# A change to a kernel

A Trainium2 kernel in Tile. Each change is traced through the code before it is run; then its result is given, and at the end why.

## The inputs

The reference program's inputs, by name, type and shape:

~~~text
x: float32 [16, 1024, 128]
adj: float32 [16, 1024, 1024]
nodemask: int32 [16, 1024]
L0_gnn_Wv: float32 [128, 128]
L0_gnn_bv: float32 [128]
L0_gnn_Wk: float32 [128, 128]
L0_gnn_bk: float32 [128]
L0_gnn_Wq: float32 [128, 128]
L0_gnn_bq: float32 [128]
L0_gnn_Wo: float32 [128, 128]
L0_gnn_bo: float32 [128]
L1_gnn_Wr1: float32 [128, 128]
L1_gnn_Wx1: float32 [128, 128]
L1_gnn_b1: float32 [128]
L1_gnn_g1: float32 [128]
L1_gnn_be1: float32 [128]
L1_gnn_Wr2: float32 [128, 128]
L1_gnn_Wx2: float32 [128, 128]
L1_gnn_b2: float32 [128]
L1_gnn_g2: float32 [128]
L1_gnn_be2: float32 [128]
L1_gnn_Wr3: float32 [128, 128]
L1_gnn_Wx3: float32 [128, 128]
L1_gnn_b3: float32 [128]
L1_gnn_g3: float32 [128]
L1_gnn_be3: float32 [128]
L1_gnn_Wl: float32 [384, 128]
L1_gnn_bl: float32 [128]
~~~

## The kernel

This version passes the check below. Parts that the changes do not touch are left out, as marked.

~~~python
from contextlib import ExitStack
import concourse.bass as bass
import concourse.tile as tile
from concourse import mybir
from concourse._compat import with_exitstack
F32 = mybir.dt.float32
BF = mybir.dt.bfloat16
H16 = mybir.dt.float16
I32 = mybir.dt.int32
AF = mybir.ActivationFunctionType
OP = mybir.AluOpType
AX = mybir.AxisListType
P = 128
B, N, D = 16, 1024, 128
NB = N // P
# ... lines 16 to 18 left out
PSUM = bass.MemoryType.PSUM
T = 10
C1 = 256
S = P + C1
ITER = 7
AB = 2
ST = 3
ONE_K = 2.0 ** 40
ZERO_K = 2.0 ** 126
ROUND = 2.0 ** 23
BIG = 4096.0
XW = D + 1
def _advance(gen, n=1):
    for _ in range(n):
        if next(gen, gen) is gen:
            return False
    return True
class Dilation:
    def __init__(self, ctx, tc, adj, accT, ones):
# ... lines 38 to 44 stand in the diff
        def const(name, shape, dtype=F32):
            return own.tile(shape, dtype, name=name, bufs=1)
        jp = const("d_jp", [P, P], I32)
        nc.gpsimd.iota(jp, pattern=[[1, P]], base=0, channel_multiplier=-1)
        self.identf, self.identb, self.identh = (const(f"d_id{i}", [P, P], t) for i, t in enumerate((F32, BF, H16)))
        for t in (self.identf, self.identb, self.identh):
            nc.vector.tensor_scalar(t, jp, 0.0, None, op0=OP.is_equal)
        self.up = const("d_up", [P, P], BF)
        nc.vector.tensor_scalar(self.up, jp, 0.0, None, op0=OP.is_gt)
        self.after = const("d_after", [P, P], BF)
        nc.vector.tensor_scalar(self.after, jp, 0.0, None, op0=OP.is_lt)
        nc.vector.scalar_tensor_tensor(self.after, self.identb, BIG, self.after, op0=OP.mult, op1=OP.add)
        self.onesb = const("d_ones", [P, P], BF)
        nc.vector.memset(self.onesb, 1.0)
        self.onesf = const("d_onesf", [P, P])
# ... lines 60 to 64 left out
        ii = const("d_ii", [P, S], I32)
        nc.gpsimd.iota(ii, pattern=[[1, S]], base=1, channel_multiplier=0)
        self.iota = const("d_iota", [P, S], H16)
        nc.vector.tensor_copy(self.iota, ii)
        mi = const("d_mi", [P, NB], I32)
        nc.gpsimd.iota(mi, pattern=[[P, NB]], base=0, channel_multiplier=1)
# ... lines 71 to 90 left out
        self.slot = const("slot", [P, B, NB], I32)
        self.A = {}
    def load(self, b):
        nc = self.nc
        ab = self.pool.tile([P, NB, N], BF, name="ab", bufs=AB)
        diag = bass.AP(tensor=ab.tensor, offset=ab.offset, ap=[list(ab.ap[0]), [N + P, NB], [1, P]])
        self.A[b] = ab, diag
        for k in range(NB):
            st = self.pool.tile([P, N], F32, name="st", bufs=ST)
            nc.sync.dma_start(st, self.adj[b, k * P:(k + 1) * P, :])
            nc.scalar.activation(ab[:, k, :], st, AF.Exp, bias=self.one_k, scale=ONE_K,
                                 accum_out=self.deg[:, b, k:k + 1])
            junk = self.pool.tile([P, N], BF, name="junk", bufs=1)
            nc.scalar.activation(junk, st, AF.Exp, scale=-ZERO_K, accum_out=self.zeros[:, b, k:k + 1])
            yield
        yield
    def mirror(self, b):
        nc = self.nc
        ab, diag = self.A[b]
        for k in range(NB):
            pt = self.psum.tile([P, NB, P], BF, name="pd")
# ... lines 112 to 120 stand in the diff
        nc.vector.scalar_tensor_tensor(junk, diag, 1.0, self.identb[:, None, :].to_broadcast([P, NB, P]),
                                       op0=OP.mult, op1=OP.mult, accum_out=self.loops[:, b:b + 1])
# ... lines 123 to 129 stand in the diff
        upper = self.pool.tile([P, NB, P], BF, name="du", bufs=1)
        nc.vector.tensor_tensor(upper, diag, self.up[:, None, :].to_broadcast([P, NB, P]), op=OP.mult)
        nc.vector.tensor_scalar(first[:, :, 0], deg, T + 0.5, None, op0=OP.is_lt)
        yield
        pf = self.psum.tile([P, NB, 2], F32, name="pd")
        for k in range(NB):
            for j in range(k):
                nc.tensor.matmul(pf[:, k, :], ab[:, j, k * P:(k + 1) * P], away[:, j, :], start=(j == 0), stop=False)
            nc.tensor.matmul(pf[:, k, :], upper[:, k, :], first[:, k, :], start=(k == 0), stop=True)
            nc.vector.scalar_tensor_tensor(away[:, k, 0:1], pf[:, k, 0:1], T + 0.5, deg[:, k:k + 1],
                                           op0=OP.add, op1=OP.is_gt)
            yield
        later = self.later[:, b % 2]
        nc.vector.scalar_tensor_tensor(later, pf[:, :, 1], -1.0, deg, op0=OP.mult, op1=OP.add)
        yield
    def sort(self, b0):
        nc = self.nc
        small = lambda name, shape, dtype=F32: self.pool.tile(shape, dtype, name=name)
        both = slice(b0, b0 + 2)
        away, later = self.away[b0 // 2 % 2], self.later
        kind = small("kind", [P, 2, 2, NB], BF)
        nc.vector.tensor_scalar(kind[:, :, 0, :], away[:, :, :, 0], -1.0, 1.0, op0=OP.mult, op1=OP.add)
        nc.vector.scalar_tensor_tensor(kind[:, :, 1, :], later, 1.5, away[:, :, :, 0], op0=OP.is_lt, op1=OP.mult)
        count = small("count", [P, 2, 2], BF)
        with nc.allow_low_precision("counts of up to 8"):
            nc.vector.tensor_reduce(count, kind, axis=AX.X, op=OP.add)
        pp = self.psum.tile([P, 5, 2, 2, NB], F32, name="pd")
        nc.tensor.matmul(pp[:, 0], self.up, kind, start=True, stop=False)
        for s in range(1, NB):
            nc.tensor.matmul(pp[:, 0, :, :, s:], self.onesb, kind[:, :, :, :NB - s], start=False, stop=(s == NB - 1))
        nc.tensor.matmul(pp[:, 1, :, :, 0], self.onesb, count, start=True, stop=True)
        yield
        size = self.sizes[:, both, :]
        nc.vector.tensor_copy(size, pp[:, 1, :, :, 0])
        rank = small("rank", [P, 2, 2, NB])
        nc.vector.tensor_copy(rank, pp[:, 0])
        core, second = (size[:, :, i:i + 1].to_broadcast([P, 2, NB]) for i in range(2))
        pos = small("pos", [P, 2, NB])
        tmp = small("tmp", [P, 2, NB])
        nc.vector.tensor_sub(pos, self.node[:, None, :].to_broadcast([P, 2, NB]), rank[:, :, 0, :])
        nc.vector.tensor_sub(pos, pos, rank[:, :, 1, :])
        nc.vector.tensor_add(pos, pos, core)
        nc.vector.scalar_tensor_tensor(tmp, pos, P - 0.5, second, op0=OP.is_gt, op1=OP.mult)
        nc.vector.tensor_add(pos, pos, tmp)
        yield
        base = small("base", [P, 2])
        nc.vector.tensor_scalar(base, size[:, :, 0], float(P), None, op0=OP.max)
        nc.vector.tensor_add(rank[:, :, 1, :], rank[:, :, 1, :], base[:, :, None].to_broadcast([P, 2, NB]))
        for i in range(2):
            nc.vector.tensor_sub(tmp, rank[:, :, i, :], pos)
            nc.vector.tensor_mul(tmp, tmp, kind[:, :, i, :])
            nc.vector.tensor_add(pos, pos, tmp)
        nc.vector.tensor_copy(self.slot[:, both, :], pos)
# ... lines 183 to 200 stand in the diff
        nc.vector.tensor_copy(used, pi[:, 1:2])
        rows = self.pool.tile([P, N], F32, name="st", bufs=ST)
        nc.gpsimd.indirect_dma_start(out=rows, out_offset=None, in_=self.adj.rearrange("b n m -> (b n) m"),
                                     in_offset=bass.IndirectOffsetOnAxis(ap=row[:, 0:1], axis=0))
        yield
        left = self.pool.tile([P, N], H16, name="left", bufs=1)
        nc.vector.tensor_tensor_scan(left[:, ::-1], rows[:, ::-1], rows[:, ::-1], 0.0, op0=OP.add, op1=OP.bypass)
        codes = self.pool.tile([P, N], H16, name="codes", bufs=1)
        nc.vector.scalar_tensor_tensor(codes, rows, 1023.0, left, op0=OP.mult, op1=OP.add)
        yield
        pt = self.psum.tile([P, NB, P], H16, name="pd")
        for k in range(NB):
            nc.tensor.transpose(pt[:, k, :], codes[:, k * P:(k + 1) * P], self.identh)
        turned = self.pool.tile([P, NB, P], H16, name="turned", bufs=1)
        nc.scalar.activation(turned, pt, AF.Copy)
        yield
        pq = self.psum.tile([P, S], F32, name="pd")
        for k in range(NB):
            nc.tensor.matmul(pq, turned[:, k, :], onehot[:, k, :], start=(k == 0), stop=(k == NB - 1))
        yield
        dg = self.pool.tile([P, P], BF, name="dg")
        nc.vector.scalar_tensor_tensor(dg, pq[:, :P], used, self.identf, op0=OP.mult, op1=OP.mult,
                                       accum_out=self.dcode[:, b:b + 1])
        nc.vector.tensor_scalar(self.own[:, b, :], dg, 512.0, None, op0=OP.is_gt)
        nc.vector.scalar_tensor_tensor(self.code[:, b, :P], pq[:, :P], used, self.up, op0=OP.mult, op1=OP.mult)
        nc.scalar.activation(self.code[:, b, P:], pq[:, P:], AF.Copy, scale=used)
        yield
    def solve(self, b0, b1):
        nc = self.nc
        G = b1 - b0
        small = lambda name, bufs=1: self.pool.tile([P, B], F32, name=name, bufs=bufs)[:, :G]
        base, even, big, skip, mid, theta, hit, half = (small(f"s{i}") for i in range(8))
        nc.vector.tensor_scalar(base, self.dcode[:, b0:b1], 0.5, -511.75, op0=OP.mult, op1=OP.add)
# ... lines 234 to 243 left out
        def live(b, cols, width):
            g = b - b0
# ... lines 246 to 248 left out
            nc.vector.tensor_scalar(m2, self.code[:, b, cols], 1.0, hit[:, g:g + 1], op0=OP.add, op1=OP.is_equal)
            nc.vector.tensor_sub(m1, m1, m2)
            return m1
        for it in range(ITER):
            thresholds(y)
            py = self.psum.tile([P, B], F32, name="pd")
            for b in range(b0, b1):
                m = live(b, slice(0, P), P)
                nc.tensor.matmul(py[:, b - b0:b - b0 + 1], m, self.half, start=True, stop=True)
# ... lines 258 to 263 left out
        nc.vector.tensor_tensor(self.moved[:, b0:b1], last, y, op=OP.not_equal)
# ... lines 265 to 268 left out
        nc.vector.tensor_scalar(u, self.dcode[:, b0:b1], -1023.0, None, op0=OP.add)
        nc.vector.tensor_scalar(um1, self.dcode[:, b0:b1], -1024.0, None, op0=OP.add)
        slots = self.pool.tile([P, 2], F32, name="slots", bufs=1)
# ... lines 272 to 274 left out
        for b in range(b0, b1):
            g = b - b0
            m = live(b, slice(0, S), S)
            po = self.psum.tile([P, 2 + 2 * P], F32, name="pd")
            for s in range(2):
                nc.tensor.matmul(po[:, s:s + 1], m[:, P + s * P:P + (s + 1) * P], self.half, start=True, stop=True)
            pl = po[:, 2:2 + P]
# ... lines 282 to 286 left out
            nc.vector.scalar_tensor_tensor(self.ones[:, b, :], po[:, :2], 0.25, valid, op0=OP.is_lt, op1=OP.mult)
            low, l2 = (self.pool.tile([P, P], BF, name=f"low{i}") for i in range(2))
            nc.vector.tensor_scalar(low, pl, um1[:, g:g + 1], thl[:, g:g + 1], op0=OP.add, op1=OP.is_gt)
            nc.vector.tensor_scalar(l2, pl, u[:, g:g + 1], htl[:, g:g + 1], op0=OP.add, op1=OP.is_equal)
            nc.vector.tensor_sub(low, low, l2)
            pa = po[:, 2 + P:]
# ... lines 293 to 300 left out
            nc.vector.reciprocal(rd[:, 1:2], rd[:, 0:1])
            nc.vector.tensor_scalar(acc, acc, rd[:, 1:2], None, op0=OP.mult)
            pt = self.psum.tile([P, P], F32, name="pd")
            nc.tensor.transpose(pt, acc, self.identf)
            nc.scalar.activation(self.accT[:, b, :], pt, AF.Copy)
            yield
    def verdict(self, nodemask, keep, recips):
# ... lines 308 to 317 left out
        nc.vector.tensor_reduce(good[:, 0:1], v, axis=AX.X, op=OP.min)
        w = wide()
        nc.vector.tensor_scalar(w, flat(self.odd), 0.5, None, op0=OP.is_lt)
        nc.vector.tensor_reduce(good[:, 1:2], w, axis=AX.X, op=OP.min)
        for i, (src, limit, op) in enumerate(((self.loops, NB - 0.5, OP.is_gt), (self.sizes[:, :, 0], P + 0.5, OP.is_lt),
# ... lines 323 to 325 left out
            nc.vector.tensor_reduce(good[:, 2 + i:3 + i], w[:, :B], axis=AX.X, op=OP.min)
        nm = self.pool.tile([P, P], I32, name="nm", bufs=1)
        nc.sync.dma_start(nm, nodemask.rearrange("b (k i) -> (b k) i", i=P))
        w = wide()
        nc.vector.tensor_scalar(w, nm, 0.0, None, op0=OP.not_equal)
        nc.vector.tensor_scalar(v, nm, 1.0, None, op0=OP.is_equal)
        nc.vector.tensor_mul(w, w, v)
        nc.vector.tensor_reduce(good[:, 6:7], w, axis=AX.X, op=OP.min)
        w = wide()
        nc.vector.tensor_scalar(w, flat(recips), 1e-37, None, op0=OP.is_gt)
        nc.vector.tensor_scalar(v, flat(recips), 2.0, None, op0=OP.is_lt)
        nc.vector.tensor_mul(w, w, v)
        nc.vector.tensor_reduce(good[:, 7:8], w, axis=AX.X, op=OP.min)
        nc.vector.tensor_reduce(good[:, 8:9], good[:, 0:8], axis=AX.X, op=OP.min)
        bad = self.pool.tile([P, 1], BF, name="bad", bufs=1)
        nc.vector.tensor_scalar(bad, good[:, 8:9], -1.0, 1.0, op0=OP.mult, op1=OP.add)
        pb = self.psum.tile([P, 1], F32, name="pd")
        nc.tensor.matmul(pb, self.onesb, bad, start=True, stop=True)
        flag = keep.tile([P, 1], I32, name="flag")
# ... lines 345 to 347 left out
def gnn_kernel(ctx: ExitStack, tc: tile.TileContext, a, out):
    nc = tc.nc
    with tc.tile_pool(name="verdict", bufs=1) as vp:
# ... lines 351 to 356 left out
def fast(ctx: ExitStack, tc: tile.TileContext, a, out, vp):
# ... lines 358 to 360 left out
    consts = ctx.enter_context(tc.tile_pool(name="consts", bufs=1))
# ... lines 362 to 364 left out
    jp = consts.tile([P, P], I32, name="jp")
    nc.gpsimd.iota(jp, pattern=[[1, P]], base=0, channel_multiplier=-1)
    identf = consts.tile([P, P], F32, name="identf")
    nc.vector.tensor_scalar(identf, jp, 0.0, None, op0=OP.is_equal)
# ... lines 369 to 409 left out
    with tc.tile_pool(name="three", bufs=2) as three:
# ... lines 411 to 414 left out
    def layernorm_T(xt, hn, hT, small, psum, tag, rstd):
        st = small.tile([P, NB, nc.vector.BN_STATS_DIM], F32, name="ln_st")
        mv = small.tile([P, NB, 2], F32, name="ln_mv")
        for k in range(NB):
            nc.vector.bn_stats(st[:, k, :], xt[:, k, :D])
# ... lines 420 to 424 left out
        for k in range(NB):
            nc.vector.tensor_scalar(hn[:, k, :], xt[:, k, :D], mv[:, k, 0:1], rs[:, k:k + 1],
# ... lines 427 to 429 left out
        for g in range(2):
            pt = psum.tile([P, 4, P], F32, name=tag)
            for k in range(4):
                nc.tensor.transpose(pt[:, k, :], hn[:, 4 * g + k, :], identf)
            yield
            nc.scalar.activation(hT[:, 512 * g:512 * g + 512], pt.rearrange("p a b -> p (a b)"), AF.Relu)
        yield
    def rstd_sqrt(var, small):
# ... lines 438 to 440 left out
        nc.vector.reciprocal(rs, sd)
        return rs
    def rstd_newton(var, small):
# ... lines 444 to 447 left out
        nt.tensor_scalar(y.bitcast(I32), ve.bitcast(I32), -0.5, float(0x5F3759DF), op0=OP.mult, op1=OP.add)
        for _ in range(3):
# ... lines 450 to 454 left out
    with ExitStack() as s1:
        dil = Dilation(s1, tc, adj, accT, kept)
        att = s1.enter_context(tc.tile_pool(name="att", bufs=2))
        aps = s1.enter_context(tc.tile_pool(name="aps", bufs=2, space=PSUM))
        recips = consts.tile([P, B, NB], F32, name="recips")
        X, Q, K, V = {}, {}, {}, {}
        def load_x(b):
            X[b] = att.tile([P, NB, XW], F32, name="xt", bufs=5)
            nc.sync.dma_start(X[b][:, :, :D], x_in[b].rearrange("(k p) d -> p k d", p=P))
            nc.vector.tensor_copy(X[b][:, :, D], dil.node)
        def project(b):
            xt = X[b]
            hn = att.tile([P, NB, D], F32, name="hn", bufs=1)
            hT = att.tile([P, N], F32, name="hT", bufs=1)
            yield from layernorm_T(xt, hn, hT, att, aps, "pm", rstd_newton)
            Q[b] = att.tile([P, N], F32, name="qT")
            K[b] = att.tile([P, N], F32, name="kT")
            vT = att.tile([P, N], F32, name="hn", bufs=1)
            V[b] = att.tile([P, NB, D + 1], F32, name="vw")
            nc.vector.memset(V[b][:, :, D], 1.0)
            for w, bias, o in ((wq, bq, Q[b]), (wk, bk, K[b]), (wv, bv, vT)):
                for g in range(2):
                    pp = aps.tile([P, 512], F32, name="pm")
                    nc.tensor.matmul(pp, w, hT[:, 512 * g:512 * g + 512], start=True, stop=True)
                    yield
                    nc.scalar.activation(o[:, 512 * g:512 * g + 512], pp, AF.Relu, bias=bias)
            for g in range(2):
                pp = aps.tile([P, 4, P], F32, name="pm")
                for k in range(4):
                    j = 4 * g + k
                    nc.tensor.matmul(pp[:, k, :], vT[:, j * P:(j + 1) * P], wo, start=True, stop=True)
                yield
                nc.vector.tensor_add(V[b][:, 4 * g:4 * g + 4, :D], pp, bo[:, None, :].to_broadcast([P, 4, P]))
            yield
        def scores(b, g, k):
            p = aps.tile([P, 512], F32, name="ps")
            c = slice(512 * g, 512 * g + 512)
            nc.tensor.matmul(p, K[b][:, k * P:(k + 1) * P], Q[b][:, c], start=True, stop=True)
            e = att.tile([P, 512], F32, name="e", bufs=16)
# ... lines 494 to 539 stand in the diff
            next(g)
            AB_[b] = dil.A[b][0]
            yield
            yield from g
        def drain(*gens):
            gens = list(gens)
            while gens:
                gens = [g for g in gens if _advance(g)]
        load_x(0)
# ... lines 549 to 569 stand in the diff
        work = s2.enter_context(tc.tile_pool(name="work", bufs=2))
        ps = s2.enter_context(tc.tile_pool(name="ps", bufs=2, space=PSUM))
        bufs = [big.tile([P, B, N], F32, name=f"h{i}") for i in range(2)]
        stats = big.tile([P, B * 2, nc.vector.BN_STATS_DIM], F32, name="stats")
        nodes = big.tile([P, B, NB], I32, name="nodes")
        def load_x2(b):
            xt = work.tile([P, NB, XW], F32, name="xt")
            nc.sync.dma_start(xt, x2_d[b].rearrange("(k p) d -> p k d", p=P))
            return xt
        def mix(k, b, hT):
            ph = ps.tile([P, 3, P], F32, name="ph")
            for s in range(3):
                nc.tensor.matmul(ph[:, s, :], hT[:, s * P:(s + 1) * P], wr[k], start=True, stop=True)
            hr = work.tile([P, 3, P], F32, name="hr")
            nc.scalar.activation(hr[:, 0, :], ph[:, 0, :], AF.Copy)
            for s in range(2):
                nc.scalar.activation(hr[:, s + 1, :], ph[:, s + 1, :], AF.Copy, scale=kept[:, b, s:s + 1])
            po = ps.tile([P, NB, P], F32, name="po")
            for g in range(2):
                nc.tensor.matmul(po[:, 4 * g:4 * g + 4, :].rearrange("p a b -> p (a b)"), ones3, bs[k],
                                 start=True, stop=False)
            for i in range(NB - 1, -1, -1):
                nc.tensor.matmul(po[:, i, :], hT[:, i * P:(i + 1) * P], wx[k], start=False, stop=(i == 4))
            nc.tensor.matmul(po[:, 0, :], accT[:, b, :], hr[:, 0, :], start=False, stop=False)
            for s in (1, 2):
                nc.tensor.matmul(po[:, s, :], identf, hr[:, s, :], start=False, stop=(s == 2))
            return po
        def normed(po):
            sq = work.tile([P, NB, P], F32, name="sq", bufs=1)
            for g in range(2):
                nc.scalar.activation(sq[:, 4 * g:4 * g + 4, :], po[:, 4 * g:4 * g + 4, :], AF.Square)
            n = work.tile([P, 4, NB], F32, name="nrm")
            nc.vector.tensor_reduce(n[:, 0], sq, axis=AX.X, op=OP.add)
            nc.vector.tensor_scalar(n[:, 1], n[:, 0], NORM_EPS2, None, op0=OP.max)
            nc.scalar.activation(n[:, 2], n[:, 1], AF.Sqrt)
            nc.vector.reciprocal(n[:, 3], n[:, 2])
            ob = work.tile([P, NB, P], F32, name="ob")
            for g in range(2):
                c = slice(4 * g, 4 * g + 4)
                nc.vector.tensor_mul(ob[:, c, :], po[:, c, :], n[:, 3, c, None].to_broadcast([P, 4, P]))
            return ob
        def turn(b, ob, dst):
            for g in range(2):
                pt = ps.tile([P, 4, P], F32, name="pt")
                for k in range(4):
                    nc.tensor.transpose(pt[:, k, :], ob[:, 4 * g + k, :], identf)
                d = dst[:, b, 512 * g:512 * g + 512]
                nc.scalar.activation(d, pt.rearrange("p a b -> p (a b)"), AF.Relu)
                nc.vector.bn_stats(stats[:, 2 * b + g, :], d)
        def batchnorm(k):
# ... lines 620 to 622 left out
            nc.vector.reciprocal(m[:, 3:4], m[:, 2:3])
# ... lines 624 to 631 left out
        def enter(b):
            xt = XT.pop(b)
            nc.vector.tensor_copy(nodes[:, b, :], xt[:, :, D])
            hn = work.tile([P, NB, D], F32, name="hn", bufs=1)
            hT = work.tile([P, N], F32, name="hT")
            for _ in layernorm_T(xt, hn, hT, work, ps, "pt", rstd_sqrt):
# ... lines 638 to 641 left out
        prev = None
        hT = enter(0)
        for b in range(B):
            po = mix(0, b, hT)
            if b + 1 < B:
                hT = enter(b + 1)
            if prev:
                turn(*prev)
            prev = (b, normed(po), bufs[0])
        turn(*prev)
        for k in (1, 2):
# ... lines 653 to 657 left out
            prev = None
            for b in range(B):
                hT = H.pop(b)
                po = mix(k, b, hT)
                if k == 2:
                    xt = XT.pop(b)
                    first = bufs[0][:, b, :]
                    PZ = []
                    for g in range(2):
# ... lines 667 to 672 left out
                        PZ.append(pz)
                if prev:
                    turn(*prev)
                if k == 2:
                    rows = first.rearrange("p (a b) -> p a b", a=NB)
                    for g in range(2):
                        nc.vector.tensor_add(rows[:, 4 * g:4 * g + 4, :], PZ[g], xt[:, 4 * g:4 * g + 4, :D])
# ... lines 680 to 683 left out
                prev = (b, normed(po), bufs[1])
            turn(*prev)
# ... lines 686 to 689 left out
        for b in range(B):
            hT = H.pop(b)
# ... lines 692 to 709 left out
def general(ctx: ExitStack, tc: tile.TileContext, a, out):
# ... lines 711 to 713 left out
    consts = ctx.enter_context(tc.tile_pool(name="consts", bufs=1))
    dram = ctx.enter_context(tc.tile_pool(name="dram", bufs=1, space=bass.MemoryType.DRAM))
    x2_d = [dram.tile([P, NB, D], F32, name=f"x2_d{b}") for b in range(B)]
    keep_d = [dram.tile([NB, B, P, P], BF, name=f"keep_d{s}") for s in range(NB)]
    adjT_d = [[dram.tile([P, NB, 512], F32, name=f"adjT_d{b}_{h}") for h in range(2)] for b in range(B)]
    jp = consts.tile([P, P], I32, name="jp")
    nc.gpsimd.iota(jp, pattern=[[1, P]], base=0, channel_multiplier=-1)
    identf = consts.tile([P, P], F32, name="identf")
    nc.vector.tensor_scalar(identf, jp, 0.0, None, op0=OP.is_equal)
    identb = consts.tile([P, P], BF, name="identb")
    nc.vector.tensor_scalar(identb, jp, 0.0, None, op0=OP.is_equal)
# ... lines 725 to 749 left out
    def layernorm_T(xt, hn, hT, small, psum, tag):
# ... lines 751 to 761 left out
        nc.vector.reciprocal(rs, sd)
# ... lines 763 to 767 left out
        for g in range(2):
            pt = psum.tile([P, 4, P], F32, name=tag)
            for k in range(4):
                nc.tensor.transpose(pt[:, k, :], hn[:, 4 * g + k, :], identf)
            yield
            nc.scalar.activation(hT[:, 512 * g:512 * g + 512], pt.rearrange("p a b -> p (a b)"), AF.Relu)
        yield
    with ExitStack() as s1:
        dil = s1.enter_context(tc.tile_pool(name="dil", bufs=1))
        dsm = s1.enter_context(tc.tile_pool(name="dsm", bufs=2))
        att = s1.enter_context(tc.tile_pool(name="att", bufs=2))
        dps = s1.enter_context(tc.tile_pool(name="dps", bufs=1, space=bass.MemoryType.PSUM))
        aps = s1.enter_context(tc.tile_pool(name="aps", bufs=2, space=bass.MemoryType.PSUM))
        zero = dil.tile([P, P], BF, name="zero")
        nc.vector.memset(zero, 0.0)
        same = dil.tile([P, B], F32, name="same")
        nc.vector.tensor_reduce(same, identf.rearrange("p (s b) -> p b s", b=B), axis=AX.X, op=OP.add)
        num_w = dil.tile([P, P], BF, name="num_w")
        nc.vector.tensor_scalar(num_w.rearrange("p (s b) -> p s b", b=B),
                                same[:, None, :].to_broadcast([P, NB, B]), U, None, op0=OP.mult)
        off_w = dil.tile([P, P], BF, name="off_w")
        nc.vector.scalar_tensor_tensor(off_w, jp, 0.0, num_w, op0=OP.is_gt, op1=OP.mult)
        seg = dil.tile([P, NB], F32, name="seg")
        nc.vector.tensor_reduce(seg, identf.rearrange("p (s b) -> p s b", b=B), axis=AX.X, op=OP.add)
        thr = dil.tile([P, NB], F32, name="thr")
        nc.vector.tensor_scalar(thr, seg, -1.5, 2.0, op0=OP.mult, op1=OP.add)
        qn = dil.tile([P, N], F32, name="qn")
        nmi = att.tile([P, N], I32, name="nmi", tag="hn", bufs=1)
        for s in range(NB):
            nc.sync.dma_start(nmi[16 * s:16 * s + 16, :], nodemask)
        nc.vector.tensor_scalar(qn, nmi, 0.0, 2048.0 * U2, op0=OP.is_equal, op1=OP.mult)
        nc.vector.tensor_scalar(qn, qn, HALF_Q * U2, None, op0=OP.add)
        nmr = att.tile([P, P], I32, name="nmr", tag="oT")
        nc.sync.dma_start(nmr, nodemask.rearrange("b (k i) -> (b k) i", i=P))
        nmf = att.tile([P, P], F32, name="nmf", tag="o")
        nc.vector.tensor_copy(nmf, nmr)
        pt = aps.tile([P, P], F32, name="pm")
        nc.tensor.transpose(pt, nmf, identf)
        nc.vector.tensor_copy(mfc, pt)
        W = {}
        def load_rows(I, c):
            if c == 0:
                W[I] = dil.tile([P, P, P], BF, name="W", bufs=2)
            stg = dil.tile([P, 8, P], F32, name="stg", bufs=3)
# ... lines 812 to 816 left out
        def load_keep(J, c):
            KC[c] = dil.tile([P, 16, P], BF, name="kc", bufs=3)
            src = keep_d[J].rearrange("I b j m -> (I b) j m")
            nc.sync.dma_start(KC[c][:16 * J], src[:16 * J, 16 * c:16 * c + 16, :])
        def step(I, r):
# ... lines 822 to 839 left out
            nc.vector.tensor_scalar(e, cm, first, None, op0=OP.is_equal)
# ... lines 841 to 846 left out
        def flip(I, g):
            if g == 0:
                KT[I] = dil.tile([P, P, P], BF, name="kt")
            pt = dps.tile([P, 8, P], BF, name="pt")
            for k in range(8):
                nc.tensor.transpose(pt[:, k, :], W[I][:, 8 * g + k, :], identb)
            nc.scalar.activation(KT[I][:, :, 8 * g:8 * g + 8], pt.rearrange("j m p -> j p m"), AF.Identity,
                                 scale=-1.0, bias=1.0)
        def store_keep(I):
            for s in list(range(I + 1, NB)) + list(range(I + 1)):
# ... lines 857 to 879 left out
        def load_adj(t):
            ad = att.tile([P, N], F32, name="adj", bufs=3)
            nc.sync.dma_start(ad, adj[t // NB, (t % NB) * P:(t % NB + 1) * P, :])
            return ad
        def load_x(b):
            xt = att.tile([P, NB, D], F32, name="xt")
            nc.sync.dma_start(xt, x_in[b].rearrange("(k p) d -> p k d", p=P))
            return xt
        def attention():
            NT = B * NB
            AD = {t: load_adj(t) for t in range(2)}
            XT = {0: load_x(0)}
            NM = {}
            def mask_bias(t):
                NM[t] = att.tile([P, N], F32, name="nb")
                nc.gpsimd.tensor_scalar(NM[t], AD[t], 1.0, NEG, op0=OP.subtract, op1=OP.mult)
            mask_bias(0)
            for b in range(B):
                xt = XT.pop(b)
                if b + 1 < B:
                    XT[b + 1] = load_x(b + 1)
                hn = att.tile([P, NB, D], F32, name="hn", bufs=1)
                hT = att.tile([P, N], F32, name="hT", bufs=1)
                yield from layernorm_T(xt, hn, hT, att, aps, "pm")
                qT = att.tile([P, N], F32, name="qT", bufs=1)
                kT = att.tile([P, N], F32, name="kT", bufs=1)
                v = att.tile([P, NB, D], F32, name="v", bufs=1)
                for w, bias, o in ((wq, bq, qT), (wk, bk, kT)):
                    for g in range(2):
                        pp = aps.tile([P, 512], F32, name="pm")
                        nc.tensor.matmul(pp, w, hT[:, 512 * g:512 * g + 512], start=True, stop=True)
                        yield
                        nc.scalar.activation(o[:, 512 * g:512 * g + 512], pp, AF.Relu, bias=bias)
                for g in range(2):
                    pp = aps.tile([P, 4, P], F32, name="pm")
# ... lines 915 to 919 left out
                    nc.scalar.activation(v[:, 4 * g:4 * g + 4, :], pp, AF.Relu)
                E, S = {}, {}
                def scores(q):
                    t = b * NB + q
                    if t + 2 < NT:
                        AD[t + 2] = load_adj(t + 2)
                    lg = att.tile([P, N], F32, name="lg")
                    ps = []
                    for g in range(2):
                        p = aps.tile([P, 512], F32, name="ps")
                        nc.tensor.matmul(p, qT[:, q * P:(q + 1) * P], kT[:, 512 * g:512 * g + 512],
                                         start=True, stop=True)
                        ps.append(p)
# ... lines 933 to 937 left out
                    nc.gpsimd.tensor_add(lg, lg, NM.pop(t))
                    AD.pop(t)
# ... lines 940 to 942 left out
                    m = att.tile([P, 4], F32, name="m", bufs=3)
                    nc.vector.tensor_reduce(m[:, 0:1], lg, axis=AX.X, op=OP.max, negate=True)
                    nc.scalar.activation(lg, lg, AF.Exp, bias=m[:, 0:1], accum_out=m[:, 1:2])
                    E[q], S[q] = lg, m
                def values(q):
                    lg, m = E.pop(q), S.pop(q)
                    eT = att.tile([P, NB, P], F32, name="eT")
                    for g in range(2):
                        pe = aps.tile([P, 4, P], F32, name="pe")
                        for k in range(4):
                            j = 4 * g + k
                            nc.tensor.transpose(pe[:, k, :], lg[:, j * P:(j + 1) * P], identf)
                        yield
                        nc.scalar.activation(eT[:, 4 * g:4 * g + 4, :], pe, AF.Copy)
                    nc.vector.reciprocal(m[:, 2:3], m[:, 1:2])
                    po = aps.tile([P, P], F32, name="pm")
                    for j in range(NB):
                        nc.tensor.matmul(po, v[:, j, :], eT[:, j, :], start=(j == 0), stop=(j == NB - 1))
                    yield
                    oT = att.tile([P, P], F32, name="oT")
                    nc.scalar.activation(oT, po, AF.Copy)
                    pw = aps.tile([P, P], F32, name="pm")
                    nc.tensor.matmul(pw, oT, wo, start=True, stop=True)
                    yield
                    o = att.tile([P, P], F32, name="o")
                    nc.vector.scalar_tensor_tensor(o, pw, m[:, 2:3], bo, op0=OP.mult, op1=OP.add)
                    nc.vector.scalar_tensor_tensor(xt[:, q, :], o, 0.0, xt[:, q, :], op0=OP.max, op1=OP.add)
                for q in range(NB + 1):
                    if q < NB:
                        yield from scores(q)
                    if q:
                        yield from values(q - 1)
# ... lines 975 to 977 left out
        at = attention()
        live, done = True, 0
        for i, _ in enumerate(dilation()):
            while live and done < pieces * (i + 1) // N:
                live = _advance(at)
                done += 1
        while live:
            live = _advance(at)
    with ExitStack() as s2:
        keepp = s2.enter_context(tc.tile_pool(name="keepp", bufs=1))
        work = s2.enter_context(tc.tile_pool(name="work", bufs=2))
        psw = s2.enter_context(tc.tile_pool(name="psw", bufs=2, space=bass.MemoryType.PSUM))
        rT = keepp.tile([P, B, N], F32, name="rT")
        stats = keepp.tile([P, B * 2, nc.vector.BN_STATS_DIM], F32, name="stats")
        def project(hT, w):
            hr = work.tile([P, NB, P], F32, name="hr")
            for g in range(2):
                pp = psw.tile([P, 4, P], F32, name="pm")
                for k in range(4):
                    j = 4 * g + k
                    nc.tensor.matmul(pp[:, k, :], hT[:, j * P:(j + 1) * P], w, start=True, stop=True)
                nc.vector.tensor_copy(hr[:, 4 * g:4 * g + 4, :], pp)
            return hr
        def self_term(po, k, hT, g):
            nc.tensor.matmul(po, wx[k], hT[:, 512 * g:512 * g + 512], start=False, stop=True)
        def squares(k, po, sq, ob, g):
            c = slice(512 * g, 512 * g + 512)
            nc.scalar.activation(ob[:, c], po, AF.Identity, bias=bs[k])
            nc.gpsimd.tensor_mul(sq[:, c], ob[:, c], ob[:, c])
        def row_scale(b, sq):
# ... lines 1008 to 1010 left out
            n = work.tile([P, 4, NB], F32, name="nrm")
            nc.vector.tensor_scalar(n[:, 0], pq, NORM_EPS2, None, op0=OP.max)
            nc.scalar.activation(n[:, 1], n[:, 0], AF.Sqrt)
            nc.vector.reciprocal(n[:, 2], n[:, 1])
            nc.vector.tensor_mul(n[:, 3], n[:, 2], mfc[:, b * NB:(b + 1) * NB])
            return n[:, 3]
        def finish(b, ob, sc):
            for g in range(2):
# ... lines 1019 to 1025 left out
                nc.scalar.activation(rT[:, b, c], ob[:, c], AF.Relu)
                nc.vector.bn_stats(stats[:, 2 * b + g, :], rT[:, b, c])
        def batchnorm(k):
# ... lines 1029 to 1031 left out
            nc.vector.reciprocal(m[:, 3:4], m[:, 2:3])
# ... lines 1033 to 1036 left out
        with ExitStack() as s3:
            r1 = s3.enter_context(tc.tile_pool(name="r1", bufs=2))
            ps1 = s3.enter_context(tc.tile_pool(name="ps1", bufs=2, space=bass.MemoryType.PSUM))
            def load_batch(b):
# ... lines 1041 to 1043 left out
                xt = r1.tile([P, NB, D], F32, name="xt")
# ... lines 1045 to 1051 left out
            A = {t: load_a(t) for t in range(2)}
            batch = {0: load_batch(0)}
            prev = None
            for b in range(B):
                kb, xt = batch.pop(b)
                if b + 1 < B:
                    batch[b + 1] = load_batch(b + 1)
                hn = r1.tile([P, NB, D], F32, name="hn", bufs=1)
                hT = r1.tile([P, N], F32, name="hT", bufs=1)
                for _ in layernorm_T(xt, hn, hT, r1, psw, "pm"):
                    pass
                hr = project(hT, wr[0])
                ob = work.tile([P, N], F32, name="ob")
                sq = work.tile([P, N], F32, name="sq", bufs=1)
                AN = {}
                def rows(s):
                    t = b * NB + s
                    if t + 2 < B * NB:
                        A[t + 2] = load_a(t + 2)
# ... lines 1071 to 1077 left out
                    nc.vector.scalar_tensor_tensor(an, A.pop(t), 1.0, kk, op0=OP.mult, op1=OP.mult,
                                                   accum_out=dg[:, 0:1])
                    nc.vector.tensor_scalar(dg[:, 1:2], dg[:, 0:1], 1.0, None, op0=OP.max)
                    nc.vector.reciprocal(dg[:, 2:3], dg[:, 1:2])
                    nc.gpsimd.tensor_scalar(an, an, dg[:, 2:3], 1.0, op0=OP.mult, op1=OP.mult)
                    AN[s] = an
                def turn(s, aT):
                    an = AN.pop(s)
                    c = (s % 4) * P
                    for g in range(2):
                        pt = psw.tile([P, 4, P], F32, name="pt")
                        for k in range(4):
                            nc.tensor.transpose(pt[:, k, :], an[:, 4 * g + k, :], identf)
                        nc.scalar.activation(aT[:, 4 * g:4 * g + 4, c:c + P], pt, AF.Copy)
                rows(0)
                for s in range(NB):
                    if s + 1 < NB:
                        rows(s + 1)
                    if s == 1 and prev:
                        finish(*prev)
# ... lines 1098 to 1100 left out
                    if s % 4 == 3:
                        g = s // 4
                        nc.scalar.dma_start(adjT_d[b][g], aT)
                        po = ps1.tile([P, 512], F32, name="po")
                        for j in range(NB):
                            nc.tensor.matmul(po, hr[:, j, :], aT[:, j, :], start=(j == 0), stop=False)
                        self_term(po, 0, hT, g)
                        squares(0, po, sq, ob, g)
                prev = (b, ob, row_scale(b, sq))
            finish(*prev)
        with ExitStack() as s3:
            r2 = s3.enter_context(tc.tile_pool(name="r2", bufs=2))
            ps2 = s3.enter_context(tc.tile_pool(name="ps2", bufs=2, space=bass.MemoryType.PSUM))
# ... lines 1114 to 1116 left out
                at_ = r2.tile([P, 4, 512], F32, name="at", bufs=4)
# ... lines 1118 to 1123 left out
            def output_part(k, hT, b, use):
                for g in range(2):
                    pz = psw.tile([P, 4, P], F32, name="pt")
# ... lines 1127 to 1135 left out
            for k in (1, 2):
# ... lines 1137 to 1139 left out
                hr = project(hT, wr[k])
                prev = None
                for b in range(B):
                    ob = work.tile([P, N], F32, name="ob")
                    sq = work.tile([P, N], F32, name="sq", bufs=1)
                    for g in range(2):
                        po = ps2.tile([P, 512], F32, name="po")
                        for q in range(2):
# ... lines 1148 to 1150 left out
                            at_ = AT.pop(i)
                            for j in range(4):
                                nc.tensor.matmul(po, hr[:, 4 * q + j, :], at_[:, j, :],
                                                 start=(q == 0 and j == 0), stop=False)
                        self_term(po, k, hT, g)
                        squares(k, po, sq, ob, g)
                        if g == 0 and prev:
                            finish(*prev)
                    output_part(k - 1, hT, b, z_set if k == 1 else z_add)
                    if b + 1 < B:
                        hT = head(b + 1, s, t)
                        hr = project(hT, wr[k])
                    prev = (b, ob, row_scale(b, sq))
                finish(*prev)
            s, t = batchnorm(2)
            for b in range(B):
                xt = r2.tile([P, NB, D], F32, name="xt")
# ... lines 1168 to 1181 left out
def kernel(**inputs):
    import numpy as np
    import concourse.bacc as bacc
    from concourse.bass_utils import run_bass_kernel_spmd
# ... lines 1186 to 1192 left out
    out = nc.dram_tensor("out_dram", (B, N, D), F32, kind="ExternalOutput").ap()
# ... lines 1194 to 1197 left out
~~~

## The check

Each version is built for the chip and then run in the instruction-level simulator with its race detector on. The run must end, and the outputs must be finite and agree with the reference within bounds. A version can fail by a data race, a semaphore race, a deadlock, NaN or inf, wrong values, a read of memory that it has not written, or a refusal by the build. The simulator fills memory that was never written with NaN and refuses most reads of bytes that still belong to an earlier tile. Tile gives a tile its slot at its first write; tiles of one tag take their slots in the order in which the code first writes them, while other ready work may be reordered; a deadlock over slots is found when the kernel is built.

## Change 1, to the kernel above

~~~diff
--- before.py
+++ after.py
@@ -38,7 +38,7 @@
         self.nc, self.adj = tc.nc, adj
         nc = self.nc
         self.accT, self.ones = accT, ones
-        self.sorted = 0
+        self.pick = {}
         self.pool = ctx.enter_context(tc.tile_pool(name="dil", bufs=2))
         self.psum = ctx.enter_context(tc.tile_pool(name="dps", bufs=2, space=PSUM))
         own = self.pool
@@ -112,9 +112,10 @@
             for j in range(k + 1):
                 nc.tensor.transpose(pt[:, j, :], ab[:, j, k * P:(k + 1) * P], self.identb)
             junk = self.pool.tile([P, NB, P], BF, name="junkv", bufs=1)
-            nc.vector.scalar_tensor_tensor(junk[:, :k + 1].rearrange("p a b -> p (a b)"),
-                                           pt[:, :k + 1].rearrange("p a b -> p (a b)"), 1.0,
-                                           ab[:, k, :(k + 1) * P], op0=OP.mult, op1=OP.not_equal,
+            n = (k + 1) * P // 2
+            nc.vector.scalar_tensor_tensor(junk.rearrange("p a b -> p (a b)")[:, :n],
+                                           pt.rearrange("p a b -> p (a b)").bitcast(I32)[:, :n], 1.0,
+                                           ab[:, k, :].bitcast(I32)[:, :n], op0=OP.mult, op1=OP.not_equal,
                                            accum_out=self.odd[:, b, k:k + 1])
             yield
         junk = self.pool.tile([P, NB, P], BF, name="junkv", bufs=1)
@@ -123,7 +124,7 @@
         yield
     def bound(self, b):
         nc = self.nc
-        ab, diag = self.A.pop(b)
+        ab, diag = self.A[b]
         deg = self.deg[:, b, :]
         first = self.first[b % 2]
         away = self.away[b // 2 % 2][:, b % 2]
@@ -183,18 +184,19 @@
         nc.vector.tensor_add(tmp, kind[:, :, 0, :], kind[:, :, 1, :])
         pick = small("pick", [P, 2, NB])
         nc.vector.scalar_tensor_tensor(pick, pos, 1.0, tmp, op0=OP.add, op1=OP.mult)
-        self.pick = pick
+        self.pick[b0] = pick
         yield
     def gather(self, b):
         nc = self.nc
         onehot = self.pool.tile([P, NB, S], H16, name="onehot", bufs=1)
         for k in range(NB):
-            nc.vector.tensor_scalar(onehot[:, k, :], self.iota, self.pick[:, b % 2, k:k + 1], None, op0=OP.is_equal)
+            nc.vector.tensor_scalar(onehot[:, k, :], self.iota, self.pick[b - b % 2][:, b % 2, k:k + 1], None, op0=OP.is_equal)
             if k % 4 == 3:
                 yield
         pi = self.psum.tile([P, 2], F32, name="pd")
         for k in range(NB):
             nc.tensor.matmul(pi, onehot[:, k, :P], self.node1[:, k, :], start=(k == 0), stop=(k == NB - 1))
+        yield
         row = self.pool.tile([P, 1], I32, name="row")
         nc.vector.tensor_scalar(row, pi[:, 0:1], float(b * N), None, op0=OP.add)
         used = self.pool.tile([P, 1], F32, name="used")
@@ -494,46 +496,49 @@
             nc.scalar.activation(e, p, AF.Exp)
             nc.vector.tensor_mul(e, e, AB_[b][:, k, c])
             return e
-        def values(b, g, E, r):
-            po = aps.tile([P, 2, D + 1], F32, name="po")
-            for i in range(2):
-                q = 2 * r + i
-                for k in range(NB):
-                    nc.tensor.matmul(po[:, i, :], E[k][:, q * P:(q + 1) * P], V[b][:, k, :],
-                                     start=(k == 0), stop=(k == NB - 1))
-            q = 4 * g + 2 * r
-            rec = recips[:, b, q:q + 2]
-            nc.vector.reciprocal(rec, po[:, :, D])
-            o = att.tile([P, 2, D], F32, name="o")
-            for i in range(2):
-                nc.vector.tensor_scalar(o[:, i, :], po[:, i, :D], 0.0, rec[:, i:i + 1], op0=OP.max, op1=OP.mult)
-            x = X[b][:, q:q + 2, :D]
-            nc.vector.tensor_add(x, x, o)
+        def values(b, g, E, i):
+            if i % 2 == 0:
+                values.po = aps.tile([P, 2, D + 1], F32, name="po")
+            po = values.po
+            for k in range(NB):
+                nc.tensor.matmul(po[:, i % 2, :], E[k][:, i * P:(i + 1) * P], V[b][:, k, :],
+                                 start=(k == 0), stop=(k == NB - 1))
+            if i % 2:
+                q = 4 * g + i - 1
+                rec = recips[:, b, q:q + 2]
+                nc.vector.reciprocal(rec, po[:, :, D])
+                o = att.tile([P, 2, D], F32, name="o")
+                for h in range(2):
+                    nc.scalar.activation(o[:, h, :], po[:, h, :D], AF.Relu, scale=rec[:, h:h + 1])
+                x = X[b][:, q:q + 2, :D]
+                nc.vector.tensor_add(x, x, o)
         def store(b):
             for k in range(NB):
                 scatter(x2_d[b], dil.slot[:, b, k:k + 1], X[b][:, k, :], f"x2_{b}")
                 if k % 2:
                     yield
             X.pop(b)
-        def graph(i):
-            if i + 1 < B:
-                yield from load_adj(i + 1)
+        def ordered(i):
             if i < B:
                 yield from dil.mirror(i)
                 yield from dil.bound(i)
-            if i % 2 and i < B:
-                yield from dil.sort(i - 1)
-            if i % 2 == 0 and i:
+                if i % 2:
+                    yield from dil.sort(i - 1)
+            if i >= 2:
                 yield from dil.gather(i - 2)
-                yield from store(i - 2)
-                yield from dil.gather(i - 1)
-            if i % 2 and i > 1:
-                yield from store(i - 2)
-            if i == B - 3:
-                yield from dil.solve(0, B - 4)
-            if i == B:
-                yield from store(B - 1)
-                yield from dil.solve(B - 4, B)
+            if 11 <= i < 13:
+                for _ in range(40):
+                    if next(solve_a, solve_a) is solve_a:
+                        break
+                    yield
+        def beside(i):
+            if i + 1 < B:
+                yield project(i + 1), 23
+                yield load_adj(i + 1), 9
+            if i >= 2:
+                yield store(i - 2), 4
+            yield ordered(i), (23 if i % 2 else 19) * (i < B) + 7 * (i >= 2) + 40 * (11 <= i < 13)
+        solve_a = dil.solve(0, 8)
         AB_ = {}
         def load_adj(b):
             g = dil.load(b)
@@ -549,21 +554,31 @@
         load_x(1)
         drain(load_adj(0), project(0))
         prev = None
+        TICKS = 4 * NB
         for i in range(B + 1):
             if i + 2 < B:
                 load_x(i + 2)
-            beside = [project(i + 1)] if i + 1 < B else []
-            beside.append(graph(i))
+            work = list(beside(i))
+            tick = 0
+            def pace():
+                nonlocal tick
+                for gen, n in work:
+                    _advance(gen, (tick + 1) * n // TICKS - tick * n // TICKS)
+                tick += 1
             for g in range(2):
                 E = []
                 for k in range(NB):
                     if i < B:
                         E.append(scores(i, g, k))
-                    if prev and k % 4 == 3:
-                        values(*prev, k // 4)
-                    beside = [w for w in beside if _advance(w, 2)]
+                    pace()
+                    if prev and k % 2:
+                        values(*prev, k // 2)
+                    pace()
                 prev = (i, g, E) if i < B else None
-            drain(*beside)
+            drain(*(gen for gen, _ in work))
+        drain(dil.gather(B - 1), store(B - 1))
+        drain(solve_a)
+        drain(dil.solve(8, B))
         flag = dil.verdict(a["nodemask"], vp, recips)
     with ExitStack() as s2:
         big = s2.enter_context(tc.tile_pool(name="big", bufs=1))
~~~

### Trace

1. Hunks in order.
- `self.sorted = 0` becomes `self.pick = {}`.
- `mirror`: the symmetry compare reads `pt` (PSUM tag `pd`) and `ab` as I32 with half the count and writes `junkv` and `odd[:, b, k]`.
- `bound`: `self.A.pop(b)` becomes `self.A[b]`.
- `sort` and `gather`: `pick` is stored per pair under `b0`, and a yield follows the `pi` matmuls.
- `values`: one query block per call, `po` kept in `values.po`, the scaling moved to `nc.scalar.activation(... AF.Relu, scale=rec)`.
- `graph` is replaced by `ordered` and `beside`; `solve_a` covers graphs 0 to 7.
- Main loop: `pace()` with counts over `TICKS`, then drains of `gather(15)`, `store(15)`, `solve_a` and `solve(8, B)`.

2. The I32 view, extents. `pt` is [P, 8, 128] BF, 2048 bytes, one bank. At k=0, n=64 words = 128 bf16, exactly transpose j=0. At k=3, n=256 words = 512 bf16. At k=7, n=512 words = the bank. Every word read was written by the `k + 1` transposes. `ab[:, k, :]` has 1024 bf16 = 512 words, so `[:, :n]` fits, and row starts are 2048-byte multiples. `junk` gets n bf16 of 1024. The output is in SBUF, so the PSUM write rule is not touched. One input is in PSUM and one in SBUF, which is allowed.

3. Does fp32 arithmetic blur the integers? The Trainium skill's VectorE page says integer operands are converted and are exact only below 2^24. `ab` holds 0 or 1.0 for valid inputs, so the words are 0, 0x3F80, 0x3F800000 and 0x3F803F80. The largest has 30 bits and needs its lowest 6 bits zero to be exact; bit 7 is the lowest set bit. All four are exact and distinct, so equal pairs compare equal and unequal ones do not. `odd` now counts words, and `verdict` asks only for `< 0.5`. Blur could arise only for other values of `ab`.

4. Does the accumulator refuse int32? The skill's page on DVE scalar operands says the accumulator read fails a type check on int32 tensors. Here the accumulator goes to `self.odd`, which `verdict` compares as counts, and the main output is BF; only the inputs are I32. The declaration of `odd` is left out, but it took the old counts and is unchanged. A residual build risk stays on this operand mix, with no printed line making it illegal.

5. `bound` without pop: the dictionary only keeps a reference. `ab` has `AB = 2` slots. In iteration i, `load_adj(i+1)` writes the slot of graph i-1, whose last readers (`scores(i-1)`, `mirror`, `bound`) were all issued and drained in iteration i-1. Closed.

6. `pick`, two slots. i=1: `sort(0)` writes `pick[0]`. i=2: `gather(0)` reads it. i=3: `sort(2)` takes the other slot, then `gather(1)` reads `pick[0]`. i=5: `sort(4)` reuses slot 0 after `gather(1)`. i=15: `sort(14)`, then `gather(13)` reads `pick[12]`. i=16: `gather(14)`; `gather(15)` follows the loop and reads `pick[14]`. The key `b - b % 2` matches `b0` every time.

7. `store(i-2)` now comes ahead of `ordered(i)`. For i=2 it needs `slot[:, 0]`, written by `sort(0)` at i=1; for i=3, `slot[:, 1]`, same sort; for i=16, `slot[:, 14]`, from i=15. X: graph b's last `values` call runs in iteration b+1, g=0, before iteration b+2. `xt` has 5 slots: at i the live graphs are i-2 to i+2, and graph i-3 was stored in iteration i-1. At the end, `values(15, 1, ...)` runs at i=16, before `store(15)`. Closed.

8. `values`. Calls occur at k=1,3,5,7 with index 0,1,2,3. Index 0 allocates `po`; index 1 fills the second 129 columns, then `q = 4g`. Index 2 allocates again; index 3 gives `q = 4g + 2`. `po` is 1032 bytes in one bank. The second group's start clears bits, not data, by the skill's PSUM page, and the first group is already finished. `E[k]` slices reach 3*128 to 512. The `e` tag has 16 slots: half h+2 writes slot 0 after half h's last read at k=7 of half h+1. Relu(rec*x) equals max(x,0)*rec for positive `rec`, and `verdict` demands `rec > 1e-37`. ScalarE may read PSUM and takes a [P,1] scale; relu and exp share a set.

9. Pacing. Each half has 8 k with two `pace()` calls, 32 ticks, so the counts are fully handed out. `_advance(gen, 0)` returns True, and exhausted generators are harmless. `nonlocal tick` binds the local of `fast`; `work` is rebound later, only after the last `pace`. `project(i+1)` writes `qT`, `kT` and `vw` into slots of graph i-1. V of i-1 is still read in g=0 of iteration i. Could the memset of V wait forever? Those matmuls are all issued in g=0, and `project(i + 1)` reaches the memset of V only in g=1, behind them, so a wait has no cycle.

10. PSUM tag `pd`, two slots. All its users in the loop (`mirror`, `bound`, `sort`, `gather`, `solve_a`) sit in the single generator `ordered`. `solve_a` can pause after 40 steps at i=11, perhaps holding `py` or `po`, since its inner yields are left out. Then `mirror(12)` takes one slot, and its next `pt` waits on the held tile. The held tile's remaining instructions are for graphs below 8 and use no later `pd` tile, so ready work can run first. No cycle in the printed lines. The banks stay pd 2, pm 2, ps 2, po 2 = 8.

11. Does `solve_a` read complete data? At i=11 it starts after `gather(9)`; it needs graphs 0 to 7, the last from i=9. Its one-slot tags s0 to s7 stay held only until their last access in `solve_a`, before `solve(8, B)` starts. Graph 15's gather is drained before that. Closed.

12. `rows` shares tag `st` (3 slots) with `load`. `load_adj` advances 9 per 32 ticks and `ordered` at least 19, so the readers of `rows` follow within a step or two. Even a third `st` tile would only wait on a scan that depends on nothing from it. The new yield after `pi` keeps the same generator order; `row` and `used` read `pi` before any later `pd` tile.

13. No fault is established. The riskiest new accesses are the I32 read of `pt`, closed by n words covering exactly the k+1 transposes, and the pause of `solve_a` with a `pd` tile held, closed by the other loop users of `pd` standing in the same generator, `ordered`, with one `pd` tile open at a time. The forecast is a pass, with a small share left for a slot deadlock or a build refusal.

Verdict before the run: it passes the check (chance of passing: 83 in 100).

### Result

The version passed the check. It also gave the right result on a Trainium2 chip.

## Why change 1 passed

A near version deadlocked:

~~~text
DeadlockException: Deadlock detected!
Tile pd_1420 (needed by I-1421, InstMatmult from kernel.py::113) is waiting for a slot of tag 'pd' (without tag= or offset=, a tile's tag is its name) of pool 'dps' (bufs=2); all of that tag's slots are held by pd_1308, pd_1401.
If the tiles on a line above must be live at the same time, raise bufs= for their tag or give some of them another tag.
  line 1204, in kernel: with tile.TileContext(nc) as tc:
~~~

From that version to this one:

~~~diff
--- before.py
+++ after.py
@@ -519,21 +519,25 @@
                     yield
             X.pop(b)
-        def ordered(b):
-            yield from dil.bound(b)
-            if b % 2:
-                yield from dil.sort(b - 1)
+        def ordered(i):
+            if i < B:
+                yield from dil.mirror(i)
+                yield from dil.bound(i)
+                if i % 2:
+                    yield from dil.sort(i - 1)
+            if i >= 2:
+                yield from dil.gather(i - 2)
+            if 11 <= i < 13:
+                for _ in range(40):
+                    if next(solve_a, solve_a) is solve_a:
+                        break
+                    yield
         def beside(i):
             if i + 1 < B:
                 yield project(i + 1), 23
                 yield load_adj(i + 1), 9
-            if i < B:
-                yield dil.mirror(i), 9
-                yield ordered(i), 14 if i % 2 else 10
             if i >= 2:
-                yield dil.gather(i - 2), 7
                 yield store(i - 2), 4
-            if 11 <= i < 13:
-                yield (solve_a if i == 11 else solve_b), 40
-        solve_a = solve_b = dil.solve(0, 8)
+            yield ordered(i), (23 if i % 2 else 19) * (i < B) + 7 * (i >= 2) + 40 * (11 <= i < 13)
+        solve_a = dil.solve(0, 8)
         AB_ = {}
         def load_adj(b):
@@ -574,4 +578,5 @@
             drain(*(gen for gen, _ in work))
         drain(dil.gather(B - 1), store(B - 1))
+        drain(solve_a)
         drain(dil.solve(8, B))
         flag = dil.verdict(a["nodemask"], vp, recips)
~~~

The change makes several generators advance inside the same `pace()` call, and tag `pd` of pool `dps` has two slots. `bound` holds `pf` over its eight yields, `sort` yields with `pp` open, `gather` yields with `pi` and with `pq` open (its `pt` is read before the yield), and `mirror` yields after each `pt`, already read by the compare. In the passing version `yield from dil.mirror(i)`, `dil.bound(i)`, `dil.sort(i - 1)`, `dil.gather(i - 2)` and the steps of `solve_a` stand in one generator, `ordered`. The first four finish with each `pd` tile before the next is first written. Only `solve_a`, stopped after its forty steps, can stay behind with an open tile; that leaves the second slot to cycle.

The near version yielded `dil.mirror(i)`, `ordered(i)`, `dil.gather(i - 2)` and `solve_a` as separate entries, so more than two open `pd` tiles could be interleaved. Its message shows this: `pd_1420`, needed by the transpose in `mirror`, waits while `pd_1308` and `pd_1401` hold both slots. The holders are likely tiles of `bound`, `sort`, `gather` or `solve`; the message does not name them or the edge that keeps them from finishing. The slot rule comes from the message, the number of open tiles from the code.

The trace in hindsight. The forecast was right. Step 10 decided it, by placing every loop user of `pd` in `ordered`. One claim there is false: "its next `pt` waits on the held tile". With two slots and at most one held by the paused `solve_a`, the next `pt` can take the slot that the previous `pt` releases. Its closing argument, that ready work can run first, does not hold either: under `tc.manual_schedule()` each engine issues in the order written, and the near version deadlocked under the same scheduler. What protects is one open tile besides the paused one. Steps 4 and 10 rest partly on left-out lines (the declaration of `odd`, the yields inside `solve`). The result settles the build doubt over the I32 operands with `accum_out`, and the slot doubt over the paused `solve_a`.

To carry over. When a change interleaves generators that share a PSUM tag, count the tiles each can leave open at a yield against `bufs`, including a generator paused part-way. Keeping the users in one sequential generator bounds that count.
